# A change to a kernel

A Trainium2 kernel in Tile. Each change is traced through the code before it is run; then its result is given, and at the end why.

## The inputs

From the reference program:

~~~python
kernel_name = 'mk_conv_preact_d4_conv_nchw256_9f6c7f'
~~~

The reference program's inputs, by name, type and shape:

~~~text
x: float32 [4, 256, 64, 64]
L0_conv_conv_w: float32 [256, 256]
L0_conv_bn1_g: float32 [256]
L0_conv_bn1_b: float32 [256]
L0_conv_bn1_m: float32 [256]
L0_conv_bn1_v: float32 [256]
L0_conv_dw_w: float32 [256, 1, 3, 3]
L0_conv_dw_b: float32 [256]
L0_conv_dwbn_g: float32 [256]
L0_conv_dwbn_b: float32 [256]
L0_conv_dwbn_m: float32 [256]
L0_conv_dwbn_v: float32 [256]
L0_conv_off_w: float32 [72, 256]
L0_conv_off_b: float32 [72]
L0_conv_mask_w: float32 [36, 256]
L0_conv_mask_b: float32 [36]
L0_conv_inproj_w: float32 [256, 256]
L0_conv_inproj_b: float32 [256]
L0_conv_outproj_w: float32 [256, 256]
L0_conv_outproj_b: float32 [256]
L0_conv_bn2_g: float32 [256]
L0_conv_bn2_b: float32 [256]
L0_conv_bn2_m: float32 [256]
L0_conv_bn2_v: float32 [256]
L0_conv_se_down_w: float32 [64, 256]
L0_conv_se_down_b: float32 [64]
L0_conv_se_up_w: float32 [256, 64]
L0_conv_se_up_b: float32 [256]
L0_conv_fc1_w: float32 [1024, 256]
L0_conv_fc1_b: float32 [1024]
L0_conv_fc2_w: float32 [256, 1024]
L0_conv_fc2_b: float32 [256]
L1_conv_qkv_w: float32 [768, 256, 1, 1]
L1_conv_qkv_bn_scale: float32 [768]
L1_conv_qkv_bn_bias: float32 [768]
L1_conv_agg_dw_w: float32 [768, 1, 5, 5]
L1_conv_agg_dw_b: float32 [768]
L1_conv_agg_pw_w: float32 [768, 1, 1, 1]
L1_conv_agg_pw_b: float32 [768]
L1_conv_proj_w: float32 [256, 512, 1, 1]
L1_conv_proj_bn_scale: float32 [256]
L1_conv_proj_bn_bias: float32 [256]
L2_conv_weights: float32 [589824, 1]
L3_conv_theta_w: float32 [128, 256]
L3_conv_theta_b: float32 [128]
L3_conv_phi_w: float32 [128, 256]
L3_conv_phi_b: float32 [128]
L3_conv_g_w: float32 [128, 256]
L3_conv_g_b: float32 [128]
L3_conv_wz_w: float32 [256, 128]
L3_conv_wz_b: float32 [256]
~~~

## The kernel

This version passes the check below. Parts that the changes do not touch are left out, as marked.

~~~python
from contextlib import ExitStack
from functools import partial
from itertools import cycle
import concourse.bass as bass
import concourse.tile as tile
from concourse import mybir
from concourse.masks import make_identity
F32 = mybir.dt.float32
I32 = mybir.dt.int32
AF = mybir.ActivationFunctionType
ALU = mybir.AluOpType
AX = mybir.AxisListType
PSUM = bass.MemoryType.PSUM
DRAM = bass.MemoryType.DRAM
P = 128
N, C, H, W = 4, 256, 64, 64
HW = H * W
KT = C // P
NB = HW // 512
NT = HW // P
G, PT = 4, 9
Q = G * PT
CT = 8
NCH = NT // CT
RP, WR, UR, BR = 14, 4, 2, 16
RS, BP = RP * PT, RP * BR
BLOCKS = [(p0, min(BP, HW - p0)) for p0 in range(0, HW, BP)]
OB = 16
TY, TX = H + 2, W + 3
LEADS = 12, 14, 16, 18
SLOPE = 0.01
CONVOLVE, OFFSETS, BINARY = NB * 9 + 26, 60, 62
FEED = NB * 40 + 8
LINEAR, LAST = 930, 620
STEPS = 300
CONV, SECOND = NB * 32 + 2, 631
EPS_BN = 1e-5
EPS_GN = 1e-5
EPS_ATT = 1e-5
VEC = {}
_at = 0
for _name, _n in (
    ("bn_g", 6), ("bn_v", 6), ("bn_b", 6), ("bn_m", 6), ("dw_b", 2), ("outproj_b", 2),
    ("fc1_b", 8), ("fc2_b", 2), ("se_down_b", 1), ("se_up_b", 2),
    ("qkv_s", 6), ("qkv_b", 6), ("agg_dw_b", 6), ("agg_pw_w", 6), ("agg_pw_b", 6),
    ("proj_s", 2), ("proj_b", 2), ("theta_b", 1), ("phi_b", 1), ("wz_b", 2),
    ("dw3", 18), ("dw5", 150),
):
    VEC[_name] = (_at, _n)
    _at += _n
NVEC = _at
ROWS = {"inproj_b": (0, C), "offmask_b": (C, 3 * Q), "g_b": (C + 3 * Q, P)}
NROWS = C + 3 * Q + P
CON = {"bd": (0, P), "oh": (P, 16), "bx": (P + 16, Q), "by": (P + 16 + Q, CT * Q),
       "gi": (P + 16 + Q + CT * Q, Q), "sel": (P + 16 + 2 * Q + CT * Q, 4 * P),
       "own": (P + 16 + 2 * Q + CT * Q + 4 * P, OB)}
NCON = P + 16 + 2 * Q + CT * Q + 4 * P + OB
class Net:
    def __init__(self, ctx, tc, a, out):
        self.tc, self.nc, self.a, self.out = tc, tc.nc, a, out
        e = ctx.enter_context
        self.cp = e(tc.tile_pool(name="const", bufs=1, side="left"))
        self.ps1 = e(tc.tile_pool(name="ps1", bufs=1, space=PSUM))
        self.mm = e(tc.tile_pool(name="mm", bufs=3, space=PSUM))
        self.banks, self.alone = cycle(["mm"]), False
        self.dp = e(tc.tile_pool(name="scratch", bufs=1, space=DRAM))
    def ps(self, name="ps"):
        tag = next(self.banks)
        return (self.mm if tag == "mm" else self.ps1).tile([P, 512], F32, name=name, tag=tag)
    def rsqrt(self, pool, v, eps, cols, name):
        nc = self.nc
        ve = pool.tile([P, cols], F32, name=name + "_ve")
        nc.vector.tensor_scalar(ve, v, eps, None, ALU.add)
        r = pool.tile([P, cols], F32, name=name + "_r")
        nc.scalar.activation(r, ve, AF.Sqrt)
        nc.vector.reciprocal(r, r)
        t = pool.tile([P, cols], F32, name=name + "_t")
        nc.vector.tensor_tensor(t, r, r, ALU.mult)
        nc.vector.tensor_tensor(t, t, ve, ALU.mult)
        nc.vector.tensor_scalar(t, t, -0.5, 1.5, ALU.mult, ALU.add)
        nc.vector.tensor_tensor(r, r, t, ALU.mult)
        return r
    def stats(self, st, x, b):
        for k in range(KT):
            self.nc.vector.bn_stats(st[:, k, b, :], x[:, k])
    def groupnorm(self, pool, st, name):
        nc = self.nc
        mv = pool.tile([P, KT, 2], F32, name=name + "_mv")
        for k in range(KT):
            nc.vector.bn_aggr(mv[:, k, :], st[:, k].rearrange("p b s -> p (b s)"))
        yield 2
        pg = self.ps(name + "_pg")
        nc.tensor.matmul(pg[:, 0:KT], self.bd8, mv[:, :, 0], start=True, stop=True)
        mg = pool.tile([P, KT], F32, name=name + "_mg")
        nc.vector.tensor_copy(mg, pg[:, 0:KT])
        d = pool.tile([P, KT], F32, name=name + "_d")
        nc.vector.tensor_tensor(d, mv[:, :, 0], mg, ALU.subtract)
        nc.vector.tensor_tensor(d, d, d, ALU.mult)
        nc.vector.tensor_tensor(d, d, mv[:, :, 1], ALU.add)
        yield 2
        pv = self.ps(name + "_pv")
        nc.tensor.matmul(pv[:, 0:KT], self.bd8, d, start=True, stop=True)
        sc = self.rsqrt(pool, pv[:, 0:KT], EPS_GN, KT, name)
        bi = pool.tile([P, KT], F32, name=name + "_bi")
        nc.vector.scalar_tensor_tensor(bi, mg, -1.0, sc, ALU.mult, ALU.mult)
        yield 4
        return sc, bi
    def folded(self, pool, out, w, sc, bi, name):
        nc = self.nc
        n = w.shape[2] // P
        ps = self.ps(name + "_pb")
        for m in range(n):
            for k in range(KT):
                nc.tensor.matmul(ps[:, m:m + 1], w[:, k, m * P:(m + 1) * P], bi[:, k:k + 1], start=k == 0, stop=k == KT - 1)
        add = pool.tile([P, n], F32, name=name + "_add")
        nc.vector.tensor_copy(add, ps[:, 0:n])
        for k in range(KT):
            nc.scalar.activation(out[:, k], w[:, k], AF.Identity, scale=sc[:, k:k + 1])
        return add
    def block(self, pool, src, b, name, **more):
        t = pool.tile([P, KT, 512], F32, name=name, **more)
        self.nc.sync.dma_start(t, src[:, :, b * 512:(b + 1) * 512])
        return t
    def vec(self, name, i=0, n=1):
        at = VEC[name][0] + i
        return self.v[:, at:at + n]
    def con(self, name):
        at, n = CON[name]
        return self.cn[:, at:at + n]
    def row(self, name):
        at, n = ROWS[name]
        return self.rows[:, at:at + n]
    def leaky(self, pool, out, ps, bias, low):
        nc = self.nc
        t = pool.tile([P, 512], F32, name="lk")
        nc.scalar.activation(t, ps, AF.Identity, bias=low, scale=SLOPE)
        nc.vector.scalar_tensor_tensor(out, ps, bias, t, ALU.add, ALU.max)
    def depthwise(self, acc, src, w, k, rows, cols, r0, bias=None, step=lambda cost: cost, out=None):
        nc = self.nc
        for t in range(k * k):
            s = src[:, r0 + t // k:r0 + t // k + rows, t % k:t % k + cols]
            wt = w[:, t:t + 1]
            if t:
                to = acc if out is None or t < k * k - 1 else out
                nc.vector.scalar_tensor_tensor(to, s, wt, acc, ALU.mult, ALU.add)
            elif bias is not None:
                nc.vector.tensor_scalar(acc, s, wt, bias, ALU.mult, ALU.add)
            else:
                nc.vector.tensor_scalar(acc, s, wt, None, ALU.mult)
            if t % 3 == 2 or t == k * k - 1:
                yield step(3.9)
    def products(self, pool, acc, src, w, k, rows, cols, r0, bias, step):
        nc = self.nc
        for t in range(k * k):
            s = src[:, r0 + t // k:r0 + t // k + rows, t % k:t % k + cols]
            if t:
                m = pool.tile([P, rows, cols], F32, name="m", tag="product", bufs=3)
                nc.scalar.activation(m, s, AF.Copy, scale=w[:, t:t + 1])
                nc.gpsimd.tensor_tensor(acc, acc, m, ALU.add)
            else:
                nc.scalar.activation(acc, s, AF.Identity, bias=bias, scale=w[:, t:t + 1])
            if t % 3 == 2 or t == k * k - 1:
                yield step(0.5)
    def setup(self):
        nc, cp, a = self.nc, self.cp, self.a
        self.v = cp.tile([P, NVEC], F32, name="vec")
        nc.sync.dma_start(self.v, a["vec"])
        self.cn = cp.tile([P, NCON], F32, name="con")
        nc.sync.dma_start(self.cn, a["con"])
        self.rows = cp.tile([P, NROWS], F32, name="rows")
        nc.sync.dma_start(self.rows, a["rows"])
        self.ow = cp.tile([P, G, C], F32, name="ow")
        nc.sync.dma_start(self.ow, a["outproj_wT"])
        self.ident = cp.tile([P, P], F32, name="ident")
        make_identity(nc, self.ident)
        self.ones = cp.tile([P, P], F32, name="ones")
        nc.vector.memset(self.ones, 1.0)
        self.bd8 = cp.tile([P, P], F32, name="bd8")
# ... lines 179 to 181 left out
        sh = cp.tile([P, 6], F32, name="bn_sh")
# ... lines 183 to 192 left out
        self.low1 = cp.tile([P, 8], F32, name="low1")
        nc.vector.tensor_scalar(self.low1, self.vec("fc1_b", n=8), SLOPE, None, ALU.mult)
        self.b5 = cp.tile([P, 6], F32, name="b5")
        nc.vector.tensor_tensor(self.b5, self.vec("agg_dw_b", n=6), self.vec("agg_pw_w", n=6), ALU.mult)
        nc.vector.tensor_tensor(self.b5, self.b5, self.vec("agg_pw_b", n=6), ALU.add)
        self.zero = cp.tile([P, TX * 2], F32, name="zero")
        nc.vector.memset(self.zero, 0.0)
        dt = self.dp.tile
        im = range(N)
        self.tab = [dt([G, TY, TX, 2, 64], F32, name=f"tab{n}") for n in im]
# ... lines 203 to 209 left out
    def binarise(self):
        nc = self.nc
        parts = [(k, slice(t, t + 3)) for k in range(KT) for t in range(0, 9, 3)]
        with self.tc.tile_pool(name="bin", bufs=1, side="left") as sp, \
                self.tc.tile_pool(name="bin2", bufs=2, side="left") as bp:
            def real(part):
                k, t = part
                w = bp.tile([P, 3, C], F32, name="w")
                nc.sync.dma_start(w, self.a["w2T"][:, k, t])
                return w
            sums = sp.tile([P, 6, C], F32, name="sums")
            for i, part in enumerate(parts):
                w = real(part)
                yield 1
                t = bp.tile([P, 3, C], F32, name="t")
                nc.vector.scalar_tensor_tensor(t, w, -1.0, w, ALU.mult, ALU.max)
                nc.vector.tensor_reduce(sums[:, i], t.rearrange("p t o -> p o t"), AX.X, ALU.add)
                yield 2
            ps = self.ps()
            for i in range(6):
                nc.tensor.matmul(ps[:, 0:C], self.ones, sums[:, i], start=i == 0, stop=i == 5)
            scale = sp.tile([P, C], F32, name="scale")
            nc.scalar.activation(scale, ps[:, 0:C], AF.Copy, scale=1.0 / (C * 9))
            yield 2
            for part in parts:
                w = real(part)
                yield 1
                t = bp.tile([P, 3, C], F32, name="t")
                s = bp.tile([P, 3, C], F32, name="s")
                nc.vector.tensor_scalar(t, w, 0.0, None, ALU.is_lt)
                nc.vector.scalar_tensor_tensor(s, w, 0.0, t, ALU.is_gt, ALU.subtract)
                nc.vector.tensor_tensor(s, s, scale.unsqueeze(1).to_broadcast([P, 3, C]), ALU.mult)
                yield 3
                nc.vector.tensor_scalar(t, w, -1.0, 1.0, ALU.max, ALU.min)
                nc.vector.tensor_tensor(s, s, t, ALU.subtract)
                nc.vector.tensor_tensor(s, s, t, ALU.add)
                nc.sync.dma_start(self.w2_d[:, part[0], part[1]], s)
                yield 3
    def weights(self, pool):
        nc = self.nc
        w = {}
        for key, name, n in (("cw", "conv_wT", C), ("iw", "inproj_wT", C), ("mw", "offmask_wT", 3 * Q)):
            w[key] = pool.tile([P, KT, n], F32, name=key)
            nc.sync.dma_start(w[key], self.a[name])
        ps = self.ps()
        for m in range(KT):
            dg = pool.tile([P, P], F32, name=f"dg{m}")
            nc.vector.tensor_scalar(dg, self.ident, self.inv[:, m:m + 1], None, ALU.mult)
            nc.tensor.matmul(ps[:, m * P:(m + 1) * P], self.ones, dg, start=True, stop=True)
        for k in range(KT):
            nc.vector.tensor_tensor(w["cw"][:, k], w["cw"][:, k], ps[:, 0:C], ALU.mult)
        return w
    def convolve(self, n, w, sp, bp, pads, used):
        nc, a = self.nc, self.a
        src = a["x"][n].rearrange("(k p) s -> p k s", p=P)
        st = sp.tile([P, KT, NB, 6], F32, name="st")
# ... lines 266 to 269 left out
        cw = sp.tile([P, KT, C], F32, name="cwf")
        sh = self.folded(sp, cw, w["cw"], sc, bi, "g0")
        nc.vector.tensor_tensor(sh, sh, self.sh[:, 0:KT], ALU.add)
        low = sp.tile([P, KT], F32, name="low")
# ... lines 274 to 288 left out
        def after(lag, f, *args):
            later.setdefault(now + lag, []).append(partial(f, *args))
        def convolved(b, x, yb, m):
            ps = self.ps1.tile([P, 512], F32, name="cv", tag="vk")
            for k in range(KT):
                nc.tensor.matmul(ps, cw[:, k, m * P:(m + 1) * P], x[:, k], start=k == 0, stop=k == KT - 1)
            t = bp.tile([P, 512], F32, name="lk")
            after(1, lambda: nc.scalar.activation(t, ps, AF.Identity, bias=low[:, m:m + 1], scale=SLOPE))
            after(1, lambda: nc.vector.scalar_tensor_tensor(yb[:, m], ps, sh[:, m:m + 1], t, ALU.add, ALU.max))
            after(2, spread, b, yb, m)
        def spread(b, yb, m):
            self.spread({c: p[:, m] for c, p in own.items()}, rw(yb[:, m]), b, 1)
            if m:
                nc.sync.dma_start(self.y_d[n][:, :, b * 512:(b + 1) * 512], yb)
                c, h = divmod(b, 2)
                for ready in [c - 1] * (b > 0 and not h) + [c] * (b == NB - 1):
                    pads.append((n, ready, own.pop(ready)))
        def projected(b, x, yb, xo, j2):
            ps = self.ps().rearrange("p (j o) -> p j o", o=C)
            for j in range(2):
                at = (2 * j2 + j) * P
                for k in range(KT):
                    nc.tensor.matmul(ps[:, j], yb[:, k, at:at + P], w["iw"][:, k], start=k == 0, stop=k == KT - 1)
            after(1, added, b, x, yb, xo, j2, ps)
        def added(b, x, yb, xo, j2, ps):
# ... lines 314 to 316 left out
            if not j2:
                return
            nc.sync.dma_start(self.xy_d[n][:, :, b * 512:(b + 1) * 512], x)
            for r in range(2):
# ... lines 321 to 326 left out
        def steps():
            last = None
            for b in range(NB + 1):
                if b < NB:
                    x = self.block(bp, src, b, "x", bufs=4)
                    yb = bp.tile([P, KT, 512], F32, name="yc", bufs=3)
                for m in range(KT):
# ... lines 334 to 338 left out
                    if last:
                        if not m:
                            xo = bp.tile([P, 4, C], F32, name="xo")
# ... lines 342 to 354 left out
    def shifts(self, first, last, mw, bp, pads, used):
        for i in range(first, last):
            while i >= len(pads):
                yield 0
            yield from self.offsets(*pads[i], mw, bp, used)
    def padded(self, pool, k, rows, pad, c, name="pad", **more):
        t = pool.tile([P, k, rows, W + 2 * pad], F32, name=name, **more)
        edges = [t[:, :, :, 0:pad], t[:, :, :, W + pad:]]
        edges += [t[:, :, 0:pad, pad:W + pad]] * (c == 0) + [t[:, :, rows - pad:, pad:W + pad]] * (c == NCH - 1)
        for v in edges:
            self.nc.vector.memset(v, 0.0)
        return t
    def spread(self, pads, v, b, pad, first=None):
        nc = self.nc
        c, h = divmod(b, 2)
        own = pads[c][:, pad + 8 * h:pad + 8 * h + 8, pad:W + pad]
        if first:
            first(own)
        else:
            nc.scalar.copy(own, v)
        if h and c + 1 < NCH:
            nc.scalar.copy(pads[c + 1][:, 0:pad, pad:W + pad], (own if first else v)[:, 8 - pad:8])
        if c and not h:
            nc.scalar.copy(pads[c - 1][:, 16 + pad:, pad:W + pad], (own if first else v)[:, 0:pad])
    def offsets(self, n, c, y, mw, bp, used):
        nc = self.nc
        t = bp.tile([P, KT, 1024], F32, name="t", bufs=1)
        for k in range(KT):
            acc = self.ps1.tile([P, 16, W], F32, name="agg", tag="agg")
            yield from self.depthwise(acc, y[:, k], self.w3[:, k], 3, 16, W, 0, bias=self.sh[:, 2 + k:3 + k])
            yield 2
            nc.scalar.activation(t[:, k], acc.rearrange("p r w -> p (r w)"), AF.Identity, scale=SLOPE)
            yield 2
            nc.vector.tensor_tensor(t[:, k], acc.rearrange("p r w -> p (r w)"), t[:, k], ALU.max)
            yield 3
        used.append(c)
        off = bp.tile([P, CT, 2 * Q], F32, name="off")
        ml = bp.tile([P, CT, Q], F32, name="ml")
# ... lines 393 to 403 left out
    def coordinates(self, bp, n, c, off, ml):
        nc = self.nc
        M = CT * Q
        loc = bp.tile([P, 2, M], F32, name="loc")
# ... lines 408 to 411 left out
        nc.vector.scalar_tensor_tensor(tq(loc[:, 1]), o4[:, :, :, 1], float(2 * CT * c), tq(self.con("by")), ALU.add, ALU.add)
        nc.vector.tensor_scalar(loc, loc, -1.0, float(W), ALU.max, ALU.min)
        li = bp.tile([P, 2, M], I32, name="li")
        nc.vector.tensor_copy(li, loc)
        f0 = bp.tile([P, 2, M], F32, name="f0")
        nc.vector.tensor_copy(f0, li)
        gt = bp.tile([P, 2, M], F32, name="gt")
# ... lines 419 to 423 left out
        t1 = bp.tile([P, M], F32, name="t1")
        nc.vector.scalar_tensor_tensor(t1, f0[:, 1], float(TX), f0[:, 0], ALU.mult, ALU.add)
        sd = bp.tile([P, CT, PT, G * 5], F32, name="sd")
# ... lines 427 to 432 left out
        mx = bp.tile([P, CT * G], F32, name="mx")
# ... lines 434 to 444 left out
        for xt, wx in ((0, w0[:, 0]), (1, loc[:, 0])):
            ax = bp.tile([P, M], F32, name="ax")
# ... lines 447 to 453 left out
    def sample(self, n, ssum):
        nc, sp = self.nc, self.sp
        table = self.tab[n].rearrange("g y x s c -> (g y x) (s c)")
        blocks, images, at, dp, dT, po, later = {}, {}, {}, {}, {}, {}, {}
        def halves(name):
            t = self.ps1.tile([P, 2, 256], F32, name=name, tag=name)
            return cycle([t[:, 0], t[:, 1]])
        accs, dps = halves("acc"), halves("dp")
        def load(b):
            p0, np_ = BLOCKS[b]
            whole, part = np_ // RP, np_ % RP
            nr = whole + (part > 0)
            sl = sp.tile([P, BR, G * 5], F32, name="sl")
            rows = self.s_d[n][p0 * PT:p0 * PT + nr * RS, :].rearrange("(r p) f -> p r f", p=RS)
            more = self.s_d[n][p0 * PT + RS:p0 * PT + (nr + 1) * RS, :].rearrange("(r p) f -> p r f", p=RS)
            nc.sync.dma_start(sl[0:RS, 0:nr], rows)
            nc.sync.dma_start(sl[RS:P, 0:nr], more[0:P - RS])
            rounds = [(r, RP) for r in range(whole)] + [(whole, part)] * (part > 0)
            blocks[b] = sl, rounds
        def weigh(b, r):
            sl, rounds = blocks[b]
            nu = min(WR, len(rounds) - r)
            wm = self.gp.tile([P, WR, 4 * G, OB], F32, name="wm")
            sh = [P, nu, 4 * G, OB]
            nc.vector.tensor_tensor(
                wm[:, 0:nu], self.con("own").unsqueeze(1).unsqueeze(1).to_broadcast(sh),
                sl[:, r:r + nu, G:].unsqueeze(3).to_broadcast(sh), ALU.mult)
            return wm
        def gathered(sl, wm, acc, r):
            r4, acc = r % WR, acc[:, r % UR * P:(r % UR + 1) * P]
            g = self.gp.tile([P, G, 256], F32, name="g", bufs=7)
            for i in range(G):
                nc.gpsimd.indirect_dma_start(
                    out=g[:, i, :], out_offset=None, in_=table,
                    in_offset=bass.IndirectOffsetOnAxis(ap=sl.bitcast(I32)[:, r, i:i + 1], axis=0))
            for x in range(2):
                for i in range(G):
                    nc.tensor.matmul(acc[32 * i:32 * i + 32, :], wm[:, r4, 4 * i + 2 * x:4 * i + 2 * x + 2, :],
                                     g[:, i, x * P:(x + 1) * P], start=x == 0, stop=x == 1)
        def moved(acc, nu, u):
            at[u] = sp.tile([P, UR, P], F32, name="at")
            nc.scalar.copy(at[u].rearrange("p v c -> p (v c)")[:, 0:nu * P], acc[:, 0:nu * P])
        def turned(nu, u):
            dp[u] = next(dps).rearrange("p (v g s o) -> p v g s o", v=UR, g=G, s=2)
            for v in range(nu):
                nc.tensor.transpose(dp[u][:, v].rearrange("p g s o -> p (g s o)"), at[u][:, v], self.ident)
        def spread(unit, b, u):
            if b not in dT:
                p0, np_ = BLOCKS[b]
                dT[b] = sp.tile([P, G, BP], F32, name="dT", bufs=1)
                images[b] = sp.tile([P, KT, BP], F32, name="yb")
                nc.sync.dma_start(images[b][:, :, 0:np_], self.y_d[n][:, :, p0:p0 + np_])
            full = sum(1 for _, m in unit if m == RP)
            for v0, v1, m in ((0, full, RP), (full, len(unit), unit[-1][1])):
                for s in range(2):
                    if v0 < v1:
                        hs = slice(64 * s, 64 * s + 64)
                        q0 = RP * (unit[0][0] + v0)
                        nc.scalar.copy(
                            dT[b][hs, :, q0:q0 + m * (v1 - v0)].rearrange("p g (v o) -> p g v o", o=m),
                            dp[u][hs, v0:v1, :, s, 0:m].rearrange("p v g o -> p g v o"))
        def project(b, m):
            np_ = BLOCKS[b][1]
            po[m] = self.ps("po")
            for k in range(G):
                nc.tensor.matmul(po[m][:, 0:np_], self.ow[:, k, m * P:(m + 1) * P], dT[b][:, k, 0:np_], start=k == 0, stop=k == G - 1)
        def add(b, m):
            ym = images[b][:, m, 0:BLOCKS[b][1]]
            nc.vector.tensor_tensor(ym, po[m][:, 0:BLOCKS[b][1]], ym, ALU.add)
        def finish(b, m):
            p0, np_ = BLOCKS[b]
            ym = images[b][:, m, 0:np_]
            nc.scalar.activation(ym, ym, AF.Identity, bias=self.sh[:, 4 + m:5 + m],
                                 scale=self.inv[:, 4 + m:5 + m], accum_out=ssum[:, m, b:b + 1])
            if m == KT - 1:
                nc.sync.dma_start(self.x2_d[n][:, :, p0:p0 + np_], images[b][:, :, 0:np_])
# ... lines 530 to 532 left out
        for i, (b, r) in enumerate(order):
# ... lines 534 to 536 left out
            if r % UR == 0:
                acc = next(accs)
            gathered(sl, wm, acc, r)
            if r == 0 and b + 1 < len(BLOCKS):
                load(b + 1)
# ... lines 542 to 547 left out
            if r % UR == UR - 1 or ends:
                unit = rounds[r - r % UR:r + 1]
                todo = [partial(moved, acc, len(unit), i), partial(turned, len(unit), i), partial(spread, unit, b, i)]
                todo = list(enumerate(todo, i + 1))
                if ends:
# ... lines 553 to 561 left out
    def feedforward(self, n, ssum, st):
        nc, tc, a = self.nc, self.tc, self.a
        with tc.tile_pool(name=f"fa{n}", bufs=1, side="right") as sp, \
                tc.tile_pool(name=f"fb{n}", bufs=2, side="right") as bp:
            f1 = sp.tile([P, KT, 4 * C], F32, name="f1")
            nc.sync.dma_start(f1, a["fc1_wT"])
            f2 = sp.tile([P, 4 * KT, C], F32, name="f2")
            nc.sync.dma_start(f2, a["fc2_wT"])
            sd = sp.tile([P, KT, 64], F32, name="sd")
            nc.sync.dma_start(sd, a["se_down_wT"])
            su = sp.tile([64, C], F32, name="su")
            nc.sync.dma_start(su, a["se_up_wT"])
            mean = sp.tile([P, KT], F32, name="mean")
# ... lines 575 to 579 left out
            dn = sp.tile([64, 1], F32, name="dn")
            nc.scalar.activation(dn, ps[0:64, 0:1], AF.Relu, bias=self.vec("se_down_b")[0:64])
            yield 2
            ex = sp.tile([P, KT], F32, name="ex")
            for m in range(KT):
                ps = self.ps()
                nc.tensor.matmul(ps[:, 0:1], su[:, m * P:(m + 1) * P], dn, start=True, stop=True)
                nc.scalar.activation(ex[:, m:m + 1], ps[:, 0:1], AF.Sigmoid, bias=self.vec("se_up_b", m))
            for k in range(KT):
                nc.scalar.activation(f1[:, k], f1[:, k], AF.Identity, scale=ex[:, k:k + 1])
            yield 6
            for b in range(NB):
                x2 = self.block(bp, self.x2_d[n], b, "x2f")
                xy = self.block(bp, self.xy_d[n], b, "xyf")
                hm = bp.tile([P, 4 * KT, 512], F32, name="hm", bufs=1)
# ... lines 595 to 609 left out
    def layer1(self, n, st, st2):
# ... lines 611 to 613 left out
        with tc.tile_pool(name=f"la{n}", bufs=1, side="right") as sp, \
                tc.tile_pool(name=f"lb{n}", bufs=2, side="right") as bp:
            qw = sp.tile([P, KT, 3 * C], F32, name="qw")
            nc.sync.dma_start(qw, a["qkv_wT"])
            pw = sp.tile([P, 4, C], F32, name="pw")
# ... lines 619 to 624 left out
            ln = sp.tile([P, 4, P], F32, name="ln")
            ld = sp.tile([P, 4, 64], F32, name="ld")
            nc.vector.memset(ld, 0.0)
            later, count, aside = [], 0, None
            room = lambda bufs, more=1: bufs + more * self.alone
            def step(cost, chains=False):
                nonlocal count
                for _ in range(1 + (self.alone and len(later) > 4)):
                    if later:
                        later.pop(0)()
                if chains:
                    count += 1
                    if count % 3 == 2 if self.alone else count in LEADS:
                        next(made, None)
                    if count % 2 and aside:
                        next(aside, None)
                return cost
            sums = self.ps1.tile([P, 2, 2, P], F32, name="vk", tag="vk")
            ks = [sp.tile([P, 2, NB], F32, name=f"ks{t}") for t in range(2)]
            ready = []
            def rows():
                for t, tiles in enumerate(((2, 4), (3, 5), (0, 1))):
                    new = lambda c: [self.padded(bp, 1, 20, 2, c, f"pad{i}", bufs=room(3, 2)) for i in range(2)]
                    pads = {0: new(0)}
                    for b in range(NB):
# ... lines 650 to 654 left out
                        for i, m in enumerate(tiles):
# ... lines 656 to 660 left out
                            if t < 2:
                                v = bp.tile([P, 512], F32, name="v", tag=f"v{i}")
                                added = {} if i else {"accum_out": ks[t][:, 0, b:b + 1]}
                                nc.scalar.activation(v, ps, AF.Relu, **bn, **added)
                                self.spread(dst, rw(v), b, 2)
                                got.append(v)
                            else:
                                self.spread(dst, None, b, 2, lambda own: nc.scalar.activation(own, rw(ps), AF.Relu, **bn))
                            if i:
# ... lines 670 to 674 left out
            def aggregate(pd, i, name, done, relu=True, **more):
                acc = self.ps1.tile([P, 16, W], F32, name="agg", tag="agg")
                out = bp.tile([P, 16, W], F32, name=name, tag="ag", bufs=room(3))
                yield from self.depthwise(acc, pd, self.w5[:, i], 5, 16, W, 0, bias=self.b5[:, i:i + 1],
                                          step=lambda cost: step(cost, True), out=out)
                end(out, done, relu, **more)
            def products(pd, i, name, done, relu=True, **more):
                out = bp.tile([P, 16, W], F32, name=name, tag="av2", bufs=3)
                yield from self.products(bp, out, pd, self.w5[:, i], 5, 16, W, 0, self.b5[:, i:i + 1], lambda cost: cost)
                end(out, done, relu, **more)
            def end(out, done, relu, **more):
                if relu:
                    later.append(lambda: nc.scalar.activation(out, out, AF.Relu, **more))
                done(out)
            def outer(t, kind, kv, vv, first, last):
                at = [slice(i, i + 256) for i in range(0, kv.shape[1], 256)]
                kts = []
                def turned(cs):
                    pt = self.ps("pt").rearrange("p (s j c) -> p s j c", s=2, j=2)
                    for j in range(2):
                        nc.tensor.transpose(pt[:, 0, j], kv[:, cs][:, j * P:(j + 1) * P], self.ident)
                        nc.tensor.transpose(pt[:, 1, j], vv[:, cs][:, j * P:(j + 1) * P], self.ident)
                    kts.append(bp.tile([P, 2, 2, P], F32, name="kt", tag="kt", bufs=4))
                    nc.scalar.copy(kts[-1], pt)
                def added(i):
                    for j in range(2):
                        nc.tensor.matmul(sums[:, t, kind], kts[i][:, 0, j], kts[i][:, 1, j],
                                         start=first and i + j == 0, stop=last and i + 1 == len(at) and j == 1,
                                         skip_group_check=True)
                def both(i):
                    if i < len(at):
                        turned(at[i])
                    if i:
                        added(i - 1)
                later.extend(partial(both, i) for i in range(len(at) + 1))
            def summed(t):
                for kind in range(2):
                    j = 2 * kind + t
                    nc.vector.tensor_tensor(ln[:, j], sums[:, t, kind], self.con("bd"), ALU.mult)
                    kk = sp.tile([P, 1], F32, name=f"kk{j}")
                    nc.vector.tensor_reduce(kk, ks[t][:, kind, 0:(NB, NCH)[kind]], AX.X, ALU.add)
                    nc.vector.tensor_scalar(ld[:, j, 16 * j:16 * j + 16], self.con("oh"), kk, None, ALU.mult)
            def output(c, qp, aq):
                qh = [[q[:, 2 + 8 * h:10 + 8 * h, 2:W + 2] for q in qp] + [v[:, 8 * h:8 * h + 8, :] for v in aq] for h in range(2)]
                rd, xv, ot = [], [], {}
                def dens():
                    pd = self.ps("den")
                    for h in range(2):
                        for j in range(4):
                            nc.tensor.matmul(pd[64 * h:64 * h + 64], ld[:, j], qh[h][j], start=j == 0, stop=j == 3)
                    rd.append(bp.tile([P, 512], F32, name="rd", tag="v1"))
                    nc.vector.tensor_scalar(rd[0], pd, EPS_ATT, None, ALU.add)
                    nc.vector.reciprocal(rd[0], rd[0])
                def head(h, j):
                    if not j:
                        xv.append(self.block(bp, self.x3_d[n], 2 * c + h, "xq", bufs=1))
                    pn = self.ps("num")
                    nc.tensor.matmul(pn, ln[:, j], qh[h][j], start=True, stop=True)
                    hs = slice(64 * h, 64 * h + 64)
                    pb = self.ps("rden")
                    nc.tensor.matmul(pb, self.con("sel")[hs, j * P:(j + 1) * P], rd[0][hs], start=True, stop=True)
                    ot[h, j] = bp.tile([P, 512], F32, name="ot", tag="kt", bufs=4)
                    nc.scalar.copy(ot[h, j], pn)
                    nc.vector.tensor_tensor(ot[h, j], ot[h, j], pb, ALU.mult)
                def proj(h, m):
                    b, x = 2 * c + h, xv[h]
                    ps = self.ps()
                    for j in range(4):
                        nc.tensor.matmul(ps, pw[:, j, m * P:(m + 1) * P], ot[h, j], start=j == 0, stop=j == 3)
                    r = bp.tile([P, 512], F32, name="pr", tag="v0")
                    nc.scalar.activation(r, ps, AF.Relu, bias=self.vec("proj_b", m), scale=self.vec("proj_s", m))
                    nc.vector.tensor_tensor(x[:, m], x[:, m], r, ALU.add)
                    if m == KT - 1:
                        self.stats(st2, x, b)
                        nc.sync.dma_start(self.x4_d[n][:, :, b * 512:(b + 1) * 512], x)
# ... lines 750 to 752 left out
            def chains():
                for _ in range(3 * NCH):
                    while not ready:
                        next(made)
                        yield None
                    t, tiles, c, pd = ready.pop(0)
                    got = {}
                    def done(i, v, t=t, c=c, pd=pd, got=got):
                        got[i] = v
                        if len(got) < 2:
                            return
                        if t == 2:
                            return output(c, pd, [got[0], got[1]])
                        outer(t, 1, fl(got[0]), fl(got[1]), False, c == NCH - 1)
                        if c == NCH - 1:
                            later.append(partial(summed, t))
                    for i, m in enumerate(tiles):
                        more = {} if t == 2 or i else {"accum_out": ks[t][:, 1, c:c + 1]}
                        yield pd[i], m, ("ak", "av")[i], partial(done, i), t == 2 or not i, more
            made, number = rows(), 0
            if self.alone:
                for _ in range(8):
                    next(made)
                    yield step(1)
            every = chains()
            def chain():
                while not (args := next(every)):
                    yield step(3)
                return args
            while number < 6 * NCH:
                count = 0 if not self.alone and number % 2 == 0 else count
                *args, more = yield from chain()
                if self.alone:
                    *slow, smore = yield from chain()
                    aside = products(*slow, **smore)
                    yield from aggregate(*args, **more)
                    *args, more = yield from chain()
                    yield from aggregate(*args, **more)
                    while next(aside, None):
                        pass
                    number += 3
                else:
                    yield from aggregate(*args, **more)
                    number += 1
            while later:
                yield step(4)
    def layer2(self, n, st, st3, side="left"):
        nc, tc = self.nc, self.tc
        with tc.tile_pool(name=f"ca{n}", bufs=1, side=side) as sp, \
                tc.tile_pool(name=f"cb{n}", bufs=2, side=side) as bp:
            w = sp.tile([P, KT, 9, C], F32, name="w2")
            nc.sync.dma_start(w, self.w2_d)
            sc, bi = yield from self.groupnorm(sp, st, "g2")
            before = []
            for b in range(NB):
                lo, hi = max(8 * b - 1, 0), min(8 * b + 9, H)
                xp = bp.tile([P, KT, 10, W + 2], F32, name="xp")
                for v in [xp[:, :, :, 0:1], xp[:, :, :, W + 1:]] + [xp[:, :, 0:1, 1:W + 1]] * (b == 0) \
                        + [xp[:, :, 9:10, 1:W + 1]] * (b == NB - 1):
                    nc.vector.memset(v, 0.0)
                for k in range(KT):
                    v = xp[:, k, lo - 8 * b + 1:hi - 8 * b + 1, 1:W + 1]
                    nc.sync.dma_start(v, self.x4_d[n][:, k, lo * W:hi * W].rearrange("p (r w) -> p r w", w=W))
                    nc.scalar.activation(v, v, AF.Identity, bias=bi[:, k:k + 1], scale=sc[:, k:k + 1])
                xv = self.block(bp, self.x4_d[n], b, "x4")
                def leave(m, ps, xv, b):
                    nc.vector.tensor_tensor(xv[:, m], xv[:, m], ps, ALU.add)
                    if m == KT - 1:
                        self.stats(st3, xv, b)
                        nc.sync.dma_start(self.x5_d[n][:, :, b * 512:(b + 1) * 512], xv)
                for m in range(KT):
                    ps = self.ps()
                    for i in range(KT * 9):
                        k, t = i // 9, i % 9
                        nc.tensor.matmul(ps, w[:, k, t, m * P:(m + 1) * P], xp[:, k, t // 3:t // 3 + 8, t % 3:t % 3 + W],
                                         start=i == 0, stop=i == KT * 9 - 1)
                        if i % 3 == 2:
                            if before:
                                before.pop()()
                            yield 2.7
                    before.append(partial(leave, m, ps, xv, b))
            before.pop()()
    def layer3(self, n, st, wide=False):
        nc, tc, a = self.nc, self.tc, self.a
        M = HW // 4
        with tc.tile_pool(name=f"na{n}", bufs=1, side="left") as sp, \
                tc.tile_pool(name=f"nb{n}", bufs=2, side="left") as bp:
            tw = sp.tile([P, KT, P], F32, name="tw")
            nc.sync.dma_start(tw, a["theta_wT"])
            fw = sp.tile([P, KT, P], F32, name="fw")
            nc.sync.dma_start(fw, a["phi_wT"])
            gw = sp.tile([P, KT, P], F32, name="gw")
            nc.sync.dma_start(gw, a["g_wT"])
            ww = sp.tile([P, C], F32, name="ww")
            nc.sync.dma_start(ww, a["wz_wT"])
            sc, bi = yield from self.groupnorm(sp, st, "g3")
            sc1 = sp.tile([P, KT], F32, name="sc1")
            nc.vector.tensor_scalar(sc1, sc, 1.0, None, ALU.add)
            bi1 = sp.tile([P, KT], F32, name="bi1")
            nc.vector.tensor_tensor(bi1, bi, self.vec("wz_b", n=2), ALU.add)
            bb = sp.tile([P, KT, P], F32, name="bb")
            ps = self.ps()
            for k in range(KT):
                nc.vector.tensor_scalar(bb[:, k], self.ones, bi[:, k:k + 1], None, ALU.mult)
                nc.tensor.matmul(ps[:, 0:P], bb[:, k], gw[:, k], start=k == 0, stop=k == KT - 1)
            gb = sp.tile([P, P], F32, name="gb")
            nc.vector.tensor_tensor(gb, ps[:, 0:P], self.row("g_b"), ALU.add)
            tb = self.folded(sp, tw, tw, sc, bi, "tw")
            nc.vector.tensor_tensor(tb, tb, self.vec("theta_b"), ALU.add)
            fb = self.folded(sp, fw, fw, sc, bi, "fw")
            nc.vector.tensor_tensor(fb, fb, self.vec("phi_b"), ALU.add)
            yield 4
            for k in range(KT):
                nc.scalar.activation(gw[:, k], gw[:, k], AF.Identity, scale=sc[:, k:k + 1])
            th = sp.tile([P, HW], F32, name="th")
            ph = sp.tile([P, M], F32, name="ph")
            gt = sp.tile([P, 8, P], F32, name="gt")
            for b in range(NB):
                x = self.block(bp, self.x5_d[n], b, "x5", tag="pT")
                ps = self.ps()
                for k in range(KT):
                    nc.tensor.matmul(ps, tw[:, k], x[:, k], start=k == 0, stop=k == KT - 1)
                nc.scalar.activation(th[:, b * 512:(b + 1) * 512], ps, AF.Identity, bias=tb)
                m1 = bp.tile([P, KT, 256], F32, name="m1", tag="pe")
                v = x.rearrange("p k (x d) -> p k x d", d=2)
                nc.vector.tensor_tensor(m1, v[:, :, :, 0], v[:, :, :, 1], ALU.max)
                v = m1.rearrange("p k (r d x) -> p k r d x", d=2, x=W // 2)
                xq = bp.tile([P, KT, P], F32, name="xq", tag="m2")
                nc.vector.tensor_tensor(xq.rearrange("p k (r x) -> p k r x", x=W // 2),
                                        v[:, :, :, 0], v[:, :, :, 1], ALU.max)
                yield 4
                ps = self.ps()
                for k in range(KT):
                    nc.tensor.matmul(ps[:, 0:P], fw[:, k], xq[:, k], start=k == 0, stop=k == KT - 1)
                for k in range(KT):
                    nc.tensor.matmul(ps[:, P:2 * P], xq[:, k], gw[:, k], start=k == 0, stop=k == KT - 1)
                nc.scalar.activation(ph[:, b * P:(b + 1) * P], ps[:, 0:P], AF.Identity, bias=fb)
                nc.vector.tensor_tensor(gt[:, b], ps[:, P:2 * P], gb, ALU.add)
                yield 2
            tv = th.rearrange("p (n j) -> p j n", j=NT)
            for b in range(NB):
                m2 = bp.tile([P, 512], F32, name="m2")
                for j in range(4):
                    if not wide:
                        s = [self.ps("s") for _ in range(2)]
                    elif j % 2:
                        s = self.ps1.tile([P, 2, 512], F32, name="s", tag="agg")
                        s = [s[:, i] for i in range(2)]
                    else:
                        s = [self.ps1.tile([P, 512], F32, name="s", tag=tag) for tag in ("acc", "dp")]
                    mx = bp.tile([P, 3], F32, name="mx3")
                    for i in range(2):
                        nc.tensor.matmul(s[i], tv[:, 4 * b + j], ph[:, i * 512:(i + 1) * 512], start=True, stop=True)
                        nc.vector.tensor_reduce(mx[:, i:i + 1], s[i], AX.X, ALU.max)
                    nc.vector.tensor_scalar(mx[:, 2:3], mx[:, 0:1], mx[:, 1:2], -1.0, ALU.max, ALU.mult)
                    yield 1.5
                    pe = bp.tile([P, M], F32, name="pe")
                    den = bp.tile([P, 3], F32, name="den3")
# ... lines 911 to 914 left out
                    nc.vector.reciprocal(den[:, 2:3], den[:, 2:3])
                    pT = bp.tile([P, 8, P], F32, name="pT")
                    for i in range(2):
                        pt = self.ps("pt").rearrange("p (m t) -> p m t", t=P)
                        for m in range(4):
                            nc.tensor.transpose(pt[:, m], pe[:, (4 * i + m) * P:(4 * i + m + 1) * P], self.ident)
                        nc.scalar.copy(pT[:, 4 * i:4 * i + 4], pt)
                    yield 3
                    ps = self.ps()
                    for m in range(8):
                        nc.tensor.matmul(ps[:, 0:P], pT[:, m], gt[:, m], start=m == 0, stop=m == 7)
                    nc.vector.tensor_scalar(m2[:, j * P:(j + 1) * P], ps[:, 0:P], den[:, 2:3], None, ALU.mult)
                    yield 3
                r = self.block(bp, self.x5_d[n], b, "r5", bufs=1)
                for k in range(KT):
                    ps = self.ps()
                    nc.tensor.matmul(ps, ww[:, k * P:(k + 1) * P], m2, start=True, stop=True)
                    nc.scalar.activation(r[:, k], r[:, k], AF.Identity, bias=bi1[:, k:k + 1], scale=sc1[:, k:k + 1])
                    nc.vector.tensor_tensor(r[:, k], r[:, k], ps, ALU.add)
                nc.sync.dma_start(self.out[n, :, b * 512:(b + 1) * 512].rearrange("(k p) s -> p k s", p=P), r)
    def run(self):
        self.setup()
        tile = lambda name, shape: self.cp.tile(shape, F32, name=name)
        ssum = [tile(f"ssum{n}", [P, KT, len(BLOCKS)]) for n in range(N)]
        st = {i: [tile(f"st{i}{n}", [P, KT, NB, 6]) for n in range(2)] for i in (1, 2, 3)}
        feed = lambda n: self.feedforward(n, ssum[n], st[1][n % 2])
        linear = lambda n: self.layer1(n, st[1][n % 2], st[2][n % 2])
        conv = lambda n, side="left": self.layer2(n, st[2][n % 2], st[3][n % 2], side)
        pooled = lambda n, wide=False: self.layer3(n, st[3][n % 2], wide)
        def second(n):
            yield from conv(n)
            yield from pooled(n)
        def beside(steps, number, *works):
            spent, open_ = [0] * len(works), set(range(len(works)))
            def advance(share):
                for j in sorted(open_):
                    work, total, lo, hi = works[j]
                    while j in open_ and lo <= share and spent[j] < total * (share - lo) / (hi - lo) or share >= hi:
                        cost = next(work, None)
                        if cost is None:
                            open_.discard(j)
                        if not cost:
                            break
                        spent[j] += cost
            for i, _ in enumerate(steps, 1):
                advance(i / number)
            while any(works[j][3] <= 1 for j in open_):
                advance(1)
        rounds = sum(-(-n_ // RP) for _, n_ in BLOCKS)
        E = mybir.EngineType
        ordered = lambda: self.tc.manual_schedule(engines={E.PE, E.DVE, E.Activation, E.Pool})
        behind = lambda n: [(feed(n), FEED, 0, 0.2), (linear(n), LINEAR, 0.2, 1)]
        with self.tc.tile_pool(name="gather", bufs=2, side="left") as self.gp, \
                self.tc.tile_pool(name="samp", bufs=2, side="left") as self.sp:
            with self.tc.tile_pool(name="pw", bufs=1, side="right") as wp, \
                    self.tc.tile_pool(name="pa", bufs=1, side="right") as sp, \
                    self.tc.tile_pool(name="pb", bufs=2, side="right") as bp:
                w = self.weights(wp)
                pads, used = [], []
                convolved = (y for i in range(1, N) for y in self.convolve(i, w, sp, bp, pads, used))
                shifted = lambda first, last: (self.shifts(first, last, w["mw"], bp, pads, used), (last - first) * OFFSETS)
                beside(range(64), 64, (self.convolve(0, w, sp, bp, pads, used), CONVOLVE, 0, 1), (*shifted(0, 1), 0.3, 1))
                with ordered():
                    beside(self.sample(0, ssum[0]), rounds, (convolved, (N - 1) * CONVOLVE, 0, 0.96), (*shifted(1, N * NCH), 0, 1))
            with ordered():
                beside(self.sample(1, ssum[1]), rounds, (self.binarise(), BINARY, 0, 0.2), *behind(0))
                for n in range(2, N):
                    beside(self.sample(n, ssum[n]), rounds, *behind(n - 1), (second(n - 2), SECOND, 0.2, 1))
        self.banks, self.alone = cycle(["mm", "acc", "mm", "dp", "mm"]), True
        rest = second(N - 2)
        beside(range(STEPS), STEPS, (feed(N - 1), FEED, 0, 0.27), (linear(N - 1), LAST, 0.27, 1), (rest, SECOND, 0.27, 1.46))
        beside(range(STEPS), STEPS, (conv(N - 1, "right"), CONV, 0, 1), (rest, 240, 0, 1))
        self.banks = cycle(["mm", "mm", "mm", "vk"])
        for _ in pooled(N - 1, True):
            pass
def build(tc, a, out):
    with ExitStack() as ctx:
        Net(ctx, tc, a, out).run()
def arrays(x, **w):
    import numpy as np
    l0, l1, l3 = "L0_conv_", "L1_conv_", "L3_conv_"
    asc = np.ascontiguousarray
    def lhsT(m):
        o, i = m.shape
        return asc(m.T.reshape(i // P, P, o).transpose(1, 0, 2))
    def cols(v):
        return v.reshape(-1, P).T
    perm = np.arange(3 * C).reshape(32, 3, 8).transpose(1, 0, 2).ravel()
    bn = ("bn1", "dwbn", "bn2")
    vec = {f"bn_{s}": np.concatenate([cols(w[f"{l0}{k}_{s}"]) for k in bn], 1) for s in "gvbm"}
    for k in ("dw_b", "outproj_b", "fc1_b", "fc2_b", "se_up_b"):
        vec[k] = cols(w[l0 + k])
    vec["se_down_b"] = np.concatenate([w[l0 + "se_down_b"], np.zeros(64, np.float32)])[:, None]
    vec["qkv_s"] = cols(w[l1 + "qkv_bn_scale"][perm])
    vec["qkv_b"] = cols(w[l1 + "qkv_bn_bias"][perm])
    for k in ("agg_dw_b", "agg_pw_w", "agg_pw_b"):
        vec[k] = cols(w[l1 + k].reshape(-1)[perm])
    vec["proj_s"] = cols(w[l1 + "proj_bn_scale"])
    vec["proj_b"] = cols(w[l1 + "proj_bn_bias"])
    for k in ("theta_b", "phi_b", "wz_b"):
        vec[k] = cols(w[l3 + k])
    vec["dw3"] = w[l0 + "dw_w"].reshape(KT, P, 9).transpose(1, 0, 2).reshape(P, -1)
    vec["dw5"] = w[l1 + "agg_dw_w"].reshape(3 * C, 25)[perm].reshape(6, P, 25).transpose(1, 0, 2).reshape(P, -1)
    assert all(vec[k].shape == (P, n) for k, (_, n) in VEC.items())
    p, q = np.arange(P), np.arange(Q)
    d = 6 * np.arange(3) - 6
    point = q % PT
    con = {
        "bd": p[:, None] // 8 == p[None] // 8,
        "oh": p[:, None] // 8 == np.arange(16)[None],
        "bx": p[:, None] % W + d[point // 3][None],
        "by": (p[:, None, None] // W + 2 * np.arange(CT)[None, :, None] + d[point % 3][None, None]).reshape(P, -1),
        "gi": np.broadcast_to((q // PT) * TY * TX + TX + 1, (P, Q)),
        "own": p[:, None] // PT == np.arange(OB)[None],
        "sel": (p[:, None, None] % 64 == 16 * np.arange(4)[None, :, None] + p[None, None] // 8).reshape(P, -1),
    }
    rows = np.concatenate([w[l0 + "inproj_b"], w[l0 + "off_b"], w[l0 + "mask_b"], w[l3 + "g_b"]])
    return {
        "x": asc(x.reshape(x.shape[0], C, HW)),
        "vec": asc(np.concatenate([vec[k] for k in VEC], 1)),
        "con": asc(np.concatenate([con[k] for k in CON], 1).astype(np.float32)),
        "rows": asc(np.broadcast_to(rows, (P, NROWS))),
        "conv_wT": lhsT(w[l0 + "conv_w"]),
        "inproj_wT": lhsT(w[l0 + "inproj_w"]),
        "offmask_wT": lhsT(np.concatenate([w[l0 + "off_w"], w[l0 + "mask_w"]])),
        "outproj_wT": asc(np.tile(w[l0 + "outproj_w"].T.reshape(G, 64, C).transpose(1, 0, 2), (2, 1, 1))),
        "se_down_wT": lhsT(w[l0 + "se_down_w"]),
        "se_up_wT": asc(w[l0 + "se_up_w"].T),
        "fc1_wT": lhsT(w[l0 + "fc1_w"]),
        "fc2_wT": lhsT(w[l0 + "fc2_w"]),
        "qkv_wT": lhsT(w[l1 + "qkv_w"].reshape(3 * C, C)[perm]),
        "proj_wT": lhsT(w[l1 + "proj_w"].reshape(C, 2 * C)),
        "w2T": asc(w["L2_conv_weights"].reshape(C, KT, P, 9).transpose(2, 1, 3, 0)),
        "theta_wT": lhsT(w[l3 + "theta_w"]),
        "phi_wT": lhsT(w[l3 + "phi_w"]),
        "g_wT": lhsT(w[l3 + "g_w"]),
        "wz_wT": asc(w[l3 + "wz_w"].T),
    }
def kernel(**inputs):
    import numpy as np
    import concourse.bacc as bacc
    from concourse.bass_utils import run_bass_kernel_spmd
    sent = arrays(**{k: np.asarray(v) for k, v in inputs.items()})
    nc = bacc.Bacc("TRN2", target_bir_lowering=False, num_devices=1)
    a = {k: nc.dram_tensor(f"in_{k}", v.shape, mybir.dt.from_np(v.dtype), kind="ExternalInput").ap()
         for k, v in sent.items()}
    out = nc.dram_tensor("out", (N, C, HW), F32, kind="ExternalOutput").ap()
    with tile.TileContext(nc) as tc:
        build(tc, a, out)
    r = run_bass_kernel_spmd(nc, [{f"in_{k}": v for k, v in sent.items()}], core_ids=[0])
    return r.results[0]["out"].reshape(N, C, H, W)
~~~

## The check

Each version is built for the chip and then run in the instruction-level simulator with its race detector on. The run must end, and the outputs must be finite and agree with the reference within bounds. A version can fail by a data race, a semaphore race, a deadlock, NaN or inf, wrong values, a read of memory that it has not written, or a refusal by the build. The simulator fills memory that was never written with NaN and refuses most reads of bytes that still belong to an earlier tile. Tile gives a tile its slot at its first write; tiles of one tag take their slots in the order in which the code first writes them, while other ready work may be reordered; a deadlock over slots is found when the kernel is built. The race detector takes semaphore waits and drains, with what follows from them, as order. Queue order serves between TensorE's matmuls and transposes, except in the row-tile case below; on another engine it does not order a compute instruction's write after an earlier compute instruction's read, whatever the distance. It also counts as data races, when nothing orders them, two engines on one PSUM bank and 32-partition quadrant, reads included; two matmuls from different row tiles of one tiling mode into one bank and quadrant; and two Pool instructions in which different Q7 cores both read or both write the same 16 partitions, the cores being counted from each operand's start partition. A wait on an engine's compute instruction covers its earlier compute instructions. Most reads of SBUF or PSUM bytes last written under another tensor's name are refused, padding included.

## Change 1, to the kernel above

~~~diff
--- before.py
+++ after.py
@@ -980,13 +980,14 @@
                 beside(self.sample(1, ssum[1]), rounds, (self.binarise(), BINARY, 0, 0.2), *behind(0))
                 for n in range(2, N):
                     beside(self.sample(n, ssum[n]), rounds, *behind(n - 1), (second(n - 2), SECOND, 0.2, 1))
-        self.banks, self.alone = cycle(["mm", "acc", "mm", "dp", "mm"]), True
-        rest = second(N - 2)
-        beside(range(STEPS), STEPS, (feed(N - 1), FEED, 0, 0.27), (linear(N - 1), LAST, 0.27, 1), (rest, SECOND, 0.27, 1.46))
-        beside(range(STEPS), STEPS, (conv(N - 1, "right"), CONV, 0, 1), (rest, 240, 0, 1))
-        self.banks = cycle(["mm", "mm", "mm", "vk"])
-        for _ in pooled(N - 1, True):
-            pass
+        with ordered():
+            self.banks, self.alone = cycle(["mm", "acc", "mm", "dp", "mm"]), True
+            rest = second(N - 2)
+            beside(range(STEPS), STEPS, (feed(N - 1), FEED, 0, 0.27), (linear(N - 1), LAST, 0.27, 1), (rest, SECOND, 0.27, 1.46))
+            beside(range(STEPS), STEPS, (conv(N - 1, "right"), CONV, 0, 1), (rest, 240, 0, 1))
+            self.banks = cycle(["mm", "mm", "mm", "vk"])
+            for _ in pooled(N - 1, True):
+                pass
 def build(tc, a, out):
     with ExitStack() as ctx:
         Net(ctx, tc, a, out).run()
~~~

### Trace

1. The diff has one hunk, at the end of `run`.
   - The tail's statements move inside `with ordered():`, where `ordered = lambda: self.tc.manual_schedule(engines={E.PE, E.DVE, E.Activation, E.Pool})`.
   - That covers the `self.banks` cycle over `mm`, `acc`, `dp`, the flag `alone`, both `beside` calls, the later `cycle(["mm", "mm", "mm", "vk"])` and `pooled(N - 1, True)`.
   - No instruction, shape, index, operand, tile or tag is added or removed. What changes is who picks the order on PE, DVE, ACT and Pool. The DMA issuer (`nc.sync`) is not in the set.

2. Space and operands. PSUM: `mm` 3 banks, `vk` 1, `agg` 2 (16 × 64 × 4 = 4096 bytes), `acc` 1, `dp` 1, so 8 of 8, as before. The SBUF pools are the same `with` blocks in the same order. No operand changes, so no operand here can be refused as illegal and no new byte is read. Closed.

3. What the fixed order means. Read by its name and its engine set, the block keeps the four engines in the order in which the code emits instructions. Outside it, ready work may pass blocked work. A matmul that must wait for a slot therefore now stops every PE instruction emitted after it. The question for each PSUM tag is: can the first write of a new tile be emitted on PE while the slot's present owner still has matmuls to be emitted later?

4. Which owners stay open across yields? In `layer2`, `ps = self.ps()` is followed by 18 matmuls with `start=i == 0, stop=i == KT * 9 - 1`, and `yield 2.7` after every third. One tile is thus open for 6 yields, and its reader `leave` runs at the next tile's `before.pop()()`. Between those yields `beside` advances the other generator, which draws its own `self.ps()` tiles.

5. Does the same thing already occur in the ordered loops that pass? Yes: `second(n - 2)` runs there beside `linear`, with `self.banks = cycle(["mm"])`. The tag `mm` has `bufs=3`, and slots come from a free pool. The convolution keeps one slot and the rest rotate through the other two. In `head`, `pn` and `pb` take two slots, and their readers on ACT and DVE do not need a later PE instruction. So an open tile in `mm` does not by itself stop PE. While one tile at a time is open and the readers of the others do not need a later PE instruction, the suspicion holds only for tags with a single slot.

6. Tags of the tail. `cycle(["mm", "acc", "mm", "dp", "mm"])` sends draws 1 and 3 (counting from 0, modulo 5) to `acc` and `dp`, both in `ps1`, whose `bufs=1`. The cycle is shared by all generators. If a convolution tile draws `acc`, the fifth draw after it is `acc` again. Are there five draws during its six yields?

7. First `beside`, `linear` against `rest`. Steps: 300. `linear` spends 620 over 0.73 of them, 219 steps, about 2.8 a step. `rest` spends 631 over 1.19, about 1.77 a step.
   - One convolution tile costs 6 × 2.7 = 16.2, so about 9 steps, in which `linear` spends about 26.
   - That is six or seven yields of 3.9. Each runs one `later` entry, or two when more than four wait.
   - Visible draws: `both` makes one, `head` makes two (`num`, `rden`), `proj` one, `dens` one. In an output phase alone, six entries of `head` give 12 draws.
   Lines in `output` and `rows` are left out, so the exact draw numbers cannot be formed. Five or more draws within one convolution tile are the ordinary case in such a phase.

8. Second `beside`, which gives firmer counts: `conv(N - 1, "right")` at 258 / 300 = 0.86 a step, `rest` at 240 / 300 = 0.8.
   - By the end of the first call `rest` has spent about 631 × 0.73 / 1.19 = 387. `layer2` takes 16 × 16.2 = 259 plus 8 for the group norm. The remaining 120 goes to `layer3`: 12 before its first loop, 8 × 6 = 48 in it, about 60 in the attention loop. At 7.5 for each `j` (1.5 + 3 + 3), about 8 of 32 `j` are done, so about 24 are left.
   - With `wide=False` each `j` draws two `s`, two `pt` and one `ps`: 5 draws, one full turn of the cycle.
   - One tile of `conv(3)` takes 16.2 / 0.86 = about 19 steps, in which `rest` spends about 15: two `j`, about 10 draws, plus two for `ww` at the end of each fourth `j`.
   Any convolution tile on `acc` or `dp` thus meets another draw of its own tag well before its 18th matmul.

9. Can all the convolution tiles of this phase land on `mm`, at positions 0, 2 and 4? Between two convolution draws lie about 10 to 12 others, so the position moves by about 11 to 13, which is 1 to 3 modulo 5. A move of 1 from 0 or 2 gives 1 or 3 at once; repeated moves of 2 give 0, 2, 4, 1; a move of 3 gives 0, 3. About a dozen tiles are drawn while `rest` is still in its attention loop. Staying off 1 and 3 throughout is not credible, even with the counts off by one or two.

10. The meeting, followed through. Convolution tile T owns `acc` and has emitted, say, 9 of 18 matmuls. `layer3` then emits its matmul or transpose into a new tile U of tag `acc`. U's first write needs T's release, which depends on all T's accessors: T's matmuls 10 to 18 and the DVE add in `leave`. On PE those matmuls stand behind U's write. U waits for T, and T's remaining matmuls wait behind U. No other engine can break this. Outside the ordered block T's matmuls need only `w` and `xp`, are ready, and may go first; that freedom is what the tail used before the change.

11. The other single-slot tags. `vk` holds `sums` through `layer1`, and the cycle draws `vk` only after both `beside` calls. `agg` is written by one `aggregate` at a time: a chain's `yield from` ends before the next begins, and `products` accumulates in SBUF. In `pooled(N - 1, True)` a single generator runs, so each tile's readers precede the next use of its tag in the code. These close.

12. Races and values. Order on the queues replaces the scheduler's choice, while Tile still emits all semaphores, so no access loses an order and no arithmetic changes. Nothing points to a race or a wrong value.

13. Forecast. The fault is a cycle over a slot of `acc` or `dp`: a single-slot PSUM tile of `layer2`, half accumulated, against a later draw of the same tag placed ahead of its remaining matmuls on PE. It would be found while the kernel is built. What stays open is the exact draw numbers in the left-out lines, and the exact strictness of the manual order.

Verdict before the run: it deadlocks (chance of passing: 8 in 100).

### Result

The version deadlocked.

~~~text
DeadlockException: Deadlock detected!
Tile x4_51037 (needed by I-51038, InstDMACopy from kernel.py::122) is waiting for a slot of tag 'x4' (without tag= or offset=, a tile's tag is its name) of pool 'cb3' (bufs=2); all of that tag's slots are held by x4_50672, x4_50847.
Tile r5_51160 (needed by I-51161, InstDMACopy from kernel.py::122) is waiting for a slot of tag 'r5' (without tag= or offset=, a tile's tag is its name) of pool 'nb2' (bufs=1); all of that tag's slots are held by r5_50939.
Tile ps_50812 (needed by I-50813, InstMatmult from kernel.py::925) is waiting for a slot of tag 'dp' of pool 'ps1' (bufs=1); all of that tag's slots are held by ps_50771.
If the tiles on a line above must be live at the same time, raise bufs= for their tag or give some of them another tag.
  line 1063, in kernel: with tile.TileContext(nc) as tc:
~~~

## Trying a fix

Step 10 found it, in the second `beside`: `ps_50812`, the `layer3` matmul at line 925, waits for `dp` (bufs=1), held by `ps_50771`, likely the open convolution tile. `x4_51037` and `r5_51160` queue behind. The repair keeps single-slot tags out of that phase.

~~~diff
--- before.py
+++ after.py
@@ -985,4 +985,5 @@
             rest = second(N - 2)
             beside(range(STEPS), STEPS, (feed(N - 1), FEED, 0, 0.27), (linear(N - 1), LAST, 0.27, 1), (rest, SECOND, 0.27, 1.46))
+            self.banks = cycle(["mm"])
             beside(range(STEPS), STEPS, (conv(N - 1, "right"), CONV, 0, 1), (rest, 240, 0, 1))
             self.banks = cycle(["mm", "mm", "mm", "vk"])
~~~

One open convolution tile leaves two `mm` slots. If both hold `s`, the next convolution tile takes its predecessor's slot, which `leave` frees without later PE work. The first `beside` keeps its cycle, since the message shows PE past it. PSUM stays at 8 banks. The risk is a second cycle hidden behind this one, most likely in `pooled(N - 1, True)`, but its single generator makes that small. Chance of passing: 86 in 100.

The patched version passed the check.

The run confirms that with `cycle(["mm"])` set before the second `beside` the ordered tail builds and passes; the patched version was not run on a chip. The holder can be named more firmly than "likely": of the tiles named `ps` in that phase, only the one of `layer2` stays open across a yield, since each `ps` of `layer3` has its readers emitted before the next yield. The patch removes the meeting on `dp` and keeps all of `ordered()`. It gives up `acc` and `dp` in that phase, leaving three slots where five served. The first `beside` still mixes them with an open `layer2` tile. It passes with its present draws, but a change of its costs could bring the same meeting there.

## Why change 1 failed

Under a fixed PE order, a write that waits for a slot must not stand ahead of a PE instruction that the slot's release needs. Here a `layer2` tile stayed half accumulated in a single-slot tag across a yield in which `layer3` drew the same tag. The rule comes from the code's order and is borne out by the message. Before the change the same draws stood outside `ordered()`, so the holder's ready matmuls could pass the blocked one.

On a chip. The build stops while the instructions are being ordered, so no program exists and nothing reaches a chip.

The trace in hindsight. The forecast was right. Step 10 decided it; its example used `acc`, the message names `dp`.

Step 8 is false at "At 7.5 for each `j`": 259.2 + 8 + 12 + 48 + 32 × 7.5 = 567.2 against `SECOND` 631, so 63.8 is missing, likely a `yield 2` in left-out lines. That gives 9.5, about 6 `j` done and 26 left, and about 1.6 `j`, or 8 draws, per convolution tile, not "about 10 draws".

Step 9 builds on it: "about 10 to 12 others" should be about 8 or 9, and its modulo argument falls with that; "About a dozen tiles" should be nearly all 16. Five draws still fit within one tile.

Step 7 took five or more draws within one tile of the first `beside` as the ordinary case, resting on left-out lines. The first `beside` kept its mixed cycle in the patched version and passed, so no fatal meeting occurred there. Step 3 rested on the name `manual_schedule`; the failing run bears out the strictness of the order.

To carry over. When interleaved generators are put under a fixed engine order, check for each tag whether all its slots can be held by tiles whose release needs a later instruction of the queue that the next write of the tag would block. A tag with one slot and a tile left half accumulated across a yield is the plainest case; it is fatal only if the same tag is in fact drawn and written in between. Recount the costs against the code's own totals before counting draws.
